# A change to a kernel

A Trainium2 kernel in raw Bass. Each change is traced through the code before it is run; then its result is given, and at the end why.

## The inputs

The reference program's inputs, by name, type and shape:

~~~text
L0_attn_hidden_states: float32 [2, 512, 256]
L0_attn_Wq: float32 [256, 256]
L0_attn_Wk: float32 [256, 64]
L0_attn_Wv: float32 [256, 64]
L0_attn_Wo: float32 [256, 256]
L0_ffn_w_gate_up: float32 [2048, 256]
L0_ffn_w_down: float32 [256, 1024]
L1_attn_W_in: float32 [768, 256]
L1_attn_b_in: float32 [768]
L1_attn_W_out: float32 [256, 256]
L1_attn_b_out: float32 [256]
L1_ffn_router_w: float32 [256, 8]
L1_ffn_gate_w: float32 [8, 256, 512]
L1_ffn_up_w: float32 [8, 256, 512]
L1_ffn_down_w: float32 [8, 512, 256]
~~~

## The kernel

This version passes the check below. Parts that the changes do not touch are left out, as marked.

~~~python
from contextlib import ExitStack
import numpy as np
import concourse.bass as bass
from concourse import mybir
ALU = mybir.AluOpType
ACT = mybir.ActivationFunctionType
F32 = mybir.dt.float32
BF16 = mybir.dt.bfloat16
F32R = mybir.dt.float32r
I32 = mybir.dt.int32
AX = mybir.AxisListType.X
P = 128
B, S, D = 2, 512, 256
TOK = B * S
NT = TOK // P
TB = S // P
KD = D // P
HEADS, KVH, HD = 16, 4, 16
GR = HEADS // KVH
QKH = HEADS + KVH
INTER = 1024
NI = INTER // P
E, EI = 8, 512
KE = EI // P
EW = 2 * KD * EI + KE * D
MT = TOK // P + E - 1
SLOTS = MT * P
SPLIT = 3
WARM_UP = 14
ROWS_WARM, TILE_WARM, SUM_WARM = 14, 10, 0
NSTACK = 6
KS = NSTACK * HD
KM = KS + SPLIT
RW = D + 4
TOKEN_COL, PROB_COL = D, D + 1
XR = TOK // P
FIRST_EXPERTS = 3
SURE = TOK // P
VW = 32
QK_AT = 8192 + 2048 + NI * S
WGU_AT = 4096
LN_EPS = 1e-5
UNITS = B * KVH
STEPS = UNITS * TB
ROT = D // 2
def const_columns():
    widths = [("ident", P), ("before", P), ("ones", P), ("cos0", TB * 8), ("sin0e", TB * 4), ("sin0o", TB * 4),
              ("cos1", TB * ROT), ("sin1e", TB * ROT // 2), ("sin1o", TB * ROT // 2),
              ("desc", E), ("full", NT), ("lower", E * E), ("tile_id", MT), ("token", NT)]
    at, out = 0, {}
    for name, w in widths:
        out[name] = (at, w)
        at += w
    return out, at
def constants():
    cols, width = const_columns()
    c = np.zeros((P, width), np.float32)
    def put(name, a):
        lo, w = cols[name]
        c[:, lo:lo + w] = np.asarray(a, np.float32).reshape(-1, w) if np.asarray(a).size != w else np.ravel(a)
    def angles(dim):
        inv = (np.float32(1.0) / np.float32(10000.0) ** (np.arange(0, dim, 2, dtype=np.float32) / np.float32(dim)))
        pos = np.arange(S, dtype=np.float32)
        f = (pos[:, None] * inv[None, :]).astype(np.float32)
        return f.reshape(TB, P, dim // 2).transpose(1, 0, 2)
# ... lines 66 to 74 left out
    put("cos1", np.repeat(np.cos(a), 2, axis=-1).reshape(P, -1))
    put("sin1e", -np.sin(a).reshape(P, -1))
    put("sin1o", np.sin(a).reshape(P, -1))
    e = np.arange(E)
    put("desc", E - e)
    put("full", np.arange(NT) * P)
    put("lower", (e[None, :] < e[:, None]).astype(np.float32).ravel())
    put("tile_id", np.arange(MT))
    put("token", p[:, None] + P * np.arange(NT)[None, :])
    return c
def empty_row():
    r = np.zeros((P, RW), np.float32)
    r.view(np.int32)[:, TOKEN_COL] = TOK
    return r
SCORES_OF = ((0, 4), (4, 9), (9, 13), (13, 16))
SLACK, AHEAD = 3, 16
class Clock:
    PE = {"prob": .22, "score": .22, "values": .9, "stack_T": .45, "gate": .65, "up": .65, "down": .43, "heads_norm": .43, "max_rows": .22,
          "attn_T": .43, "wo": 1.7, "wo_half": 1.7, "rows_T": .43, "logits": 3.4}
    AFTER = .07
    ROWS_MOVED = 3.7
    def __init__(self):
        self.now = {"pe": 0., "act": 0., "dve": 0.}
        self.done = {}
    def needs(self, item):
        kind = item[0]
        if kind == "prob":
            _, n, hh = item
            out = [("exp", GR * n + hh - 2)]
            return out + [("moved", n // TB)] if hh == 0 and n % TB == 0 else out
        if kind == "score":
            return [("max", item[1] - 2)]
        if kind == "values":
            return [("exp", GR * item[1] + GR - 1)] + ([("oTs", item[1] // TB - 1)] if item[1] % TB == 0 else [])
        if kind in ("gate", "up", "down"):
            bank = {"gate": "bank6", "up": "bank7"}.get(kind, "bank" + str(6 + item[1] % 2))
            return [(bank,)] if item[2] == 0 else []
        if kind == "heads_norm":
            return [("oTs", item[1]), ("misc",)]
        if kind == "max_rows":
            return [("parts", item[1]), ("misc",)]
        if kind in ("stack_T", "attn_T", "wo", "rows_T", "logits"):
            return [("misc",)]
        return []
    def start(self, item):
        return max([self.now["pe"]] + [self.done.get(k, 0.) for k in self.needs(item)])
    def other(self, engine, time, what, since=0.):
        self.now[engine] = max(self.now[engine], since + self.AFTER) + time
        self.done[what] = self.now[engine] + self.AFTER
    def run(self, item):
        kind = item[0]
        if kind in self.PE:
# ... lines 127 to 130 left out
        elif kind == "score":
            self.other("dve", .6, ("max", item[1]), t)
        elif kind == "gate" and item[2]:
            self.other("act", .48, ("tanh",), t)
        elif kind == "up":
            self.other("dve", .6, ("bank7",) if item[2] else ("bank6",), t if item[2] else self.done[("tanh",)])
        elif kind == "down" and item[2] == NI - 1:
            self.other("act", .27, ("tanh",), t)
# ... lines 139 to 146 left out
        elif kind in ("heads_norm", "wo"):
            self.other("dve", {"heads_norm": .8, "wo": 1.3}[kind], ("misc",), t)
        elif kind in ("stack_T", "attn_T", "rows_T", "logits"):
# ... lines 150 to 154 left out
        elif kind in ("slots", "norm_sums", "norm_root"):
            self.other("dve", {"slots": .55, "norm_sums": 1.2, "norm_root": .7}[kind], (kind,))
def attention_plan():
    fill = []
    for b in range(B):
        for i in range(NI):
            fill += [("gate", b * NI + i, k) for k in range(KD)] + [("up", b * NI + i, k) for k in range(KD)]
        for j in range(TB):
            fill += [("down", b * TB + j, i) for i in range(NI)]
    cost = {"gate": 3, "up": 3, "down": 2}
    total = sum(cost[f[0]] for f in fill)
    spent = 0
    after = {}
    def due(step, h, *stages):
        after.setdefault((step, h), []).extend(stages)
# ... lines 170 to 174 left out
    for c, where in enumerate(((1, 1), (2, 1), (3, 1), (4, 0), (5, 3), (6, 1), (7, 1), (8, 1), (9, 3), (10, 1))):
        due(*where, ("stack_T", 1, c))
    due(8, 0, ("round", 1, 0))
    due(8, 3, ("round", 1, 1))
# ... lines 179 to 184 left out
    last = B - 1
# ... lines 186 to 188 left out
    end = [("heads_out", UNITS - 1), qkv1[0], ("heads_norm", UNITS - 1), qkv1[1], ("routing_start",), ("attn_T", last, 1), qkv1[2],
           ("wo", last, 0), ("norm_sums", last, 0), ("wo", last, 1), ("norm_sums", last, 1),
           *[("norm_root", last, stage) for stage in range(4)], ("norm_apply", last), *qkv1[3:],
           ("rows_T", last, 0), ("rows_T", last, 1), ("rope1", 0), ("logits", last)]
    plan = []
    def emit():
        nonlocal spent
        f = fill.pop(0)
        spent += cost[f[0]]
        plan.append(f)
        if f[0] == "up":
            plan.append(("gated", f[1]) if f[2] == 0 else ("hidden", f[1]))
        return plan[-1]
    def early(n):
        for _ in range(n):
            emit()
    early(2 * KD)
    plan += [("stack_T", 0, c) for c in (8, 0, 1, 9, 2, 3, 4, 5, 6, 7)]
    later = []
    for m in range(16):
        plan.append(("score", m))
        if m % 2:
            if emit()[0] in ("gated", "hidden"):
                later.append(plan.pop())
    plan += [("max_parts", 0)] + later[:2] + [("max_rows", 0)] + later[2:]
    early(4)
    start = spent
    clock = Clock()
    def put(item, pace):
        while fill and (spent < pace - SLACK or spent < pace + AHEAD and clock.start(item) > clock.now["pe"] + 0.1
                        and clock.start(fill[0]) < clock.start(item) - 0.1):
            clock.run(fill[0])
            emit()
        clock.run(item)
        plan.append(item)
    for n in range(STEPS):
        u, t = divmod(n, TB)
        due_from, due_to = (16 * ((n + 1) // TB + 1) + m for m in SCORES_OF[(n + 1) % TB])
        scores = [("score", m) for m in range(due_from, due_to) if m < 16 * UNITS]
        if n == 0:
            scores = [("score", 16 + m) for m in range(SCORES_OF[1][1])]
        for hh in range(GR):
            pace = start + (total - start) * (GR * n + hh + 1) / (GR * STEPS)
            items = [("prob", n, hh)]
            if hh == 1 and n > 0:
                items.append(("values", n - 1))
            cut = -(-len(scores) // (GR - hh))
            items += scores[:cut]
            scores = scores[cut:]
            if u + 1 < UNITS and (t, hh) == (TB - 1, 0):
                items.append(("max_rows", u + 1))
            if u + 1 < UNITS and (t, hh) == (TB - 2, 2):
                items.append(("max_parts", u + 1))
            for item in items + after.pop((n, hh), []):
                put(item, pace)
    while fill:
        emit()
    plan += [("values", STEPS - 1)] + end
    assert not after
    assert not fill
    return plan
def side_work(i):
    return {0: [("norm", 1)], 1: [("sum", 1)], 2: [("branch", 2)], 3: [("branch", 3)]}.get(i, [])
def two_gated_blocks(nc, x_in, wqkv_in, wo_in, wgu_in, wdn_in, win_in, bin_in, wout_in, bout_in,
                     router_in, experts_in, const_in, empty_in, out):
    cols, cwidth = const_columns()
    plan = attention_plan()
    early_c = cols["cos1"][0]
    xs_dram = nc.dram_tensor("slot_rows", (SLOTS, RW), F32, kind="Internal").ap()
    y_dram = nc.dram_tensor("expert_results", (TOK, D), F32, kind="Internal").ap()
    with ExitStack() as ctx:
        def sb(name, shape, dt=F32):
            return ctx.enter_context(nc.sbuf_tensor(name, shape, dt))
        def sem(name):
            return ctx.enter_context(nc.semaphore(name))
        def two_views(name, shape, parts):
            with nc.sbuf_tensor(name, shape, F32) as whole:
                pass
            assert sum(words for words, _ in parts) == int(np.prod(shape[1:]))
            return [whole] + [sb(f"{name}_{n}", [P, words], dt) for n, (words, dt) in enumerate(parts)]
# ... lines 269 to 299 left out
        def slot_row(i, lo=0, hi=RW):
            a = i % XR
            if a < 3:
                return xs[:, a, lo:hi]
            return late[:, (a - 3) * RW + lo:(a - 3) * RW + hi]
        def const(name):
            lo, w = cols[name]
            return cst[:, lo:lo + w]
        def before_tile(level, shift=0):
            at_ = 14 * E * level + (4 - shift) * E
            return tanh_g[:, 1, at_:at_ + NT * E + E]
# ... lines 311 to 315 left out
        def in_experts(words):
            at[0] += words
            assert at[0] <= E * EW
            return Wm[:, at[0] - words:at[0]]
# ... lines 320 to 347 left out
        def w_high(k, lo, hi):
            if (k, lo // INTER) == (KD - 1, 1):
                return w_high_rest[:, lo - INTER:hi - INTER]
            return w_high_words[:, 2 * INTER * k + lo:2 * INTER * k + hi]
        def w_low(k, lo, hi):
            return w_low_words[:, 2 * INTER * k + lo:2 * INTER * k + hi]
        def x_high(b, k):
            return (x_high1 if b else x_high0)[:, S * k:S * k + S]
        def x_low(b, k):
            return x_low_words[:, TOK * k + S * b:TOK * k + S * b + S]
        weight_pieces = [(k, INTER * half) for half in range(2) for k in range(KD)]
        ps = ctx.enter_context(nc.psum_tensor("ps", [P, 8, 512], F32))
# ... lines 360 to 362 left out
        names = ("acol_psum acol_ready act_step attn_T_ready branch_free branch_psum branch_ready const_loaded "
# ... lines 364 to 369 left out
                 "up_free up_ready v_copied values_done vone wdn_loaded wgu_loaded wo_loaded wo_ready "
                 "wqkv_loaded wsc_ready x1_part xnT_psum xnT_ready xsT_ready xs_T y_half y_ready y_tanh ").split()
        s = {n: sem(n) for n in names}
        row_sem = [sem(f"max_rows_moved{a}") for a in range(2)]
# ... lines 374 to 379 left out
        def score_at(m):
            u, r = divmod(m, 16)
            return u // KVH, u % KVH, r // TB, r % TB
# ... lines 383 to 387 left out
        end_use = {it: n for n, it in enumerate(end_bank)}
        for it in plan:
            if it in end_bank:
                continue
            if it[0] in ("gate", "up") and it[2] == 0:
                b_ = (2 if it[1] == 2 else 6) + int(it[0] == "up")
            elif it[0] == "down" and it[2] == 0:
                b_ = 6 + it[1] % 2
            elif it[0] in ("max_rows", "heads_norm", "attn_T", "wo", "rows_T", "logits") or it[:2] == ("stack_T", 1):
                misc_use[it] = len(misc_use)
                continue
            else:
                continue
            bank_use[it[:2]] = (b_, uses[b_])
            uses[b_] += 1
        def place(it):
            if it in end_bank:
                return ps[:, end_bank[it], :], s["end_free"], end_use[it] + 1
            return misc, s["misc_free"], misc_use[it] + 1
        branch_bank = (7, 6, 7, 7)
        q_bank = (0, 1, 2, 5)
        def biased(j):
            return j + 1 if j < 1 else j
        def qkv1_bank(j):
            lo = 6 if j % 2 == 0 else 3
            return ps[:, lo:lo + 2, :]
        free_sem = {2: s["early_gate_free"], 3: s["early_up_free"], 6: s["gate_free"], 7: s["up_free"]}
        stack_order = [it[2] for it in plan if it[:2] == ("stack_T", 0)]
        stack_bank = (4, 5, 2, 3)
        def stacked(b, c, n):
            src = ps[0:KS, stack_bank[n % 4] if b == 0 else 5, :].bitcast(BF16)
            dst = qs[0:KS, b, 2 * c:2 * c + 2, :] if c < 8 else ks[0:KS, b, 2 * c - 16:2 * c - 14, :]
            return src, dst
        def tiles_from(eng, n_tiles, i, tile, drain):
            if i == MT:
                drain(i)
                return
            with eng.If(n_tiles > i):
                tile(i)
                tiles_from(eng, n_tiles, i + 1, tile, drain)
            with eng.Else():
                drain(i)
        def place_in_stack(a, h0=0, h1=QKH):
            return stack.rearrange("p (j h) c -> p j h c", j=TB)[:, :, h0:h1, HD * a:HD * a + HD]
        def prepare(b, stage, eng, ops, chain):
# ... lines 433 to 453 left out
            elif stage == 1:
                if b:
                    eng.wait_ge(s["stack_T"], 10 * b)
                ops.tensor_copy(slot(0), rows).then_inc(s["first_part"], 1)
                eng.wait_ge(s["first_part"], b + 1)
# ... lines 459 to 481 left out
        def key_norms(b, eng, ops, chain):
            eng.wait_ge(s["ksum_sq"], b + 1)
            chain(ops.tensor_scalar_max(st1[:, 0, TB * b:TB * b + TB], st1[:, 3, TB * b:TB * b + TB], 1e-24))
            for stage in range(4):
                inverse_root(TB * b, TB * b + TB, stage, ops, chain)
        @block.sync
        def _(sp):
# ... lines 489 to 499 left out
            for u in range(UNITS):
                b, g = divmod(u, KVH)
                sp.wait_ge(s["misc_free"], misc_use[("max_rows", u)] + 1)
                for part in range(SPLIT):
                    sp.dma_start(qs[KS + part:KS + part + 1, b, GR * g:GR * g + GR, :],
# ... lines 505 to 508 left out
            def expert_here(e):
                sp.wait_ge(exp_loaded[e], 16)
                sp.sem_inc(s["experts_here"], 1)
            def load_rows(i):
                sp.dma_start(slot_row(i), xs_dram[P * i:P * i + P, :]).then_inc(x_sem[i % XR], 16)
# ... lines 514 to 529 left out
            def reload_rows(i):
                if i + XR < MT:
                    sp.wait_ge(s["xs_T"], i + 1)
                    sp.wait_ge(y_store[i % 2], 16 * (i // 2 + 1))
                    load_rows(i + XR)
# ... lines 535 to 548 left out
        def _(pool):
# ... lines 550 to 555 left out
            def lower_weights(piece):
                k, lo = weight_pieces[piece]
                pool.wait_ge(s["w_high_ready"], piece + 1)
                w = wgu[:, k, lo:lo + INTER]
                nc.gpsimd.tensor_tensor(w_low(k, lo, lo + INTER), w, w_high(k, lo, lo + INTER).bitcast(F32), ALU.subtract).then_inc(s["w_low_ready"], 1)
            def lower_rows(b):
                for k in range(KD):
                    pool.wait_ge(s["x_high_ready"], KD * b + k + 1)
                    pool.wait_ge(s["qkv_psum"], TB * (b + 1))
                    xk = xnT[:, k, S * b:S * b + S]
                    nc.gpsimd.tensor_tensor(x_low(b, k), xk, x_high(b, k).bitcast(F32), ALU.subtract).then_inc(s["x_low_ready"], 1)
# ... lines 567 to 572 left out
            def chain(ins):
                steps[0] += 1
                ins.then_inc(s["pool_step"], 1)
                pool.wait_ge(s["pool_step"], steps[0])
# ... lines 577 to 579 left out
            def key_times_value(b):
                pool.wait_ge(s["rope_q"], b + 1)
                nc.gpsimd.tensor_tensor(kv[:, TB * b:TB * b + TB, :], qkv1[b][:, :, D:2 * D], qkv1[b][:, :, 2 * D:3 * D], ALU.mult
                                        ).then_inc(s["kv_ready"], 1)
# ... lines 584 to 598 left out
            def store(i):
                pool.wait_ge(s["y_ready"], i + 1)
                nc.gpsimd.indirect_dma_start(
                    out=y_dram[:, :], out_offset=bass.IndirectOffsetOnAxis(ap=slot_row(i, TOKEN_COL, TOKEN_COL + 1).bitcast(I32), axis=0),
                    in_=ysb[:, i % 2, :], in_offset=None, bounds_check=TOK - 1, oob_is_err=False).then_inc(y_store[i % 2], 16)
            def all_stored(n):
                for a in range(2):
                    pool.wait_ge(y_store[a], 16 * ((n + 1 - a) // 2))
                pool.sem_inc(s["results_stored"], 1)
# ... lines 608 to 617 left out
        def _(act):
            steps = [0]
            def chain(ins):
                steps[0] += 1
                ins.then_inc(s["act_step"], 1)
                act.wait_ge(s["act_step"], steps[0])
            def apply_norm(b):
                act.wait_ge(s["std_ready"], B + b + 1)
                act.wait_ge(s["up_ready"], NI)
                for j in range(TB * b, TB * b + TB):
                    nc.scalar.activation(xn[:, j, 0:D], x[:, j, :], ACT.Identity, scale=st1[:, 4, j:j + 1], bias=st1[:, 5, j:j + 1]
                                         ).then_inc(s["rows_norm"], 1)
            for k in range(KD):
                act.wait_ge(s["xnT_psum"], k + 1)
                nc.scalar.activation(xnT[:, k, 0:S], ps[:, k, :], ACT.Copy).then_inc(s["xnT_ready"], 1)
            def projections(b):
                lo = 4 - 4 * b
                act.wait_ge(s["qkv_psum"], TB * (b + 1))
                for c in range(2):
                    nc.scalar.activation(qk[:, TB * b + 2 * c:TB * b + 2 * c + 2, :], ps[:, lo + 2 * c:lo + 2 * c + 2, 0:QKH * HD],
                                         ACT.Copy).then_inc(s["qk_copied"], 1)
                nc.scalar.activation(vaug[:, TB * b:TB * b + TB, :, 0:HD],
                                     ps[:, lo:lo + TB, QKH * HD:QKH * HD + KVH * HD].rearrange("p j (g c) -> p j g c", g=KVH),
                                     ACT.Copy).then_inc(s["v_copied"], 1)
            def round_weights(piece):
                k, lo = weight_pieces[piece]
                nc.scalar.activation(w_high(k, lo, lo + INTER), wgu[:, k, lo:lo + INTER], ACT.Copy).then_inc(s["w_high_ready"], 1)
            def round_rows(b, k):
                act.wait_ge(s["xnT_ready"], KD * (b + 1))
                nc.scalar.activation(x_high(b, k), xnT[:, k, S * b:S * b + S], ACT.Copy).then_inc(s["x_high_ready"], 1)
            act.wait_ge(s["wgu_loaded"], 16)
# ... lines 649 to 660 left out
            def key_squares(b):
                for j in range(TB * b, TB * b + TB):
                    act.wait_ge(s["rope_q"], b + 1)
                    chain(nc.scalar.activation(squares, qkv1[b][:, j % TB, D:2 * D], ACT.Square, accum_out=st1[:, 2, j:j + 1]))
                nc.scalar.activation(st1[:, 3, TB * b:TB * b + TB], st1[:, 2, TB * b:TB * b + TB], ACT.Copy).then_inc(s["ksum_sq"], 1)
            for it in plan:
                kind = it[0]
                if kind == "qkv1" and it[1:] == (1, 2):
                    act.wait_ge(s["qkv1_psum"], 2)
                    act.wait_ge(s["stack_T"], 10 * B)
                    nc.scalar.activation(qkv1[0][:, 1, :], qkv1_bank(1).rearrange("p a n -> p (a n)")[:, 0:3 * D], ACT.Copy
                                         ).then_inc(s["qkv1_copied"], 1)
                elif kind == "round":
                    act.wait_ge(s["parts_done"], 1)
                    round_rows(*it[1:])
                elif kind == "prob":
                    _, n, hh = it
                    act.wait_ge(s["prob_ready"], 4 * n + hh + 1)
                    if n >= 2 and hh == 0:
                        act.wait_ge(s["values_done"], n - 1)
                    nc.scalar.activation(probs[:, n % 2, hh, :], ps[:, 2 + hh % 2, :], ACT.Exp,
                                         scale=float(HD) ** -0.5).then_inc(s["exp_done"], 1)
                elif kind == "stack_T":
                    _, b, c = it
                    n = stack_order.index(c) if b == 0 else 10 + c
                    if b or n % 2 == 0:
                        src, dst = stacked(b, c, n)
                        act.wait_ge(s["stack_T"], n + 1)
                        nc.scalar.activation(dst, src.rearrange("p (h s) -> p h s", h=2), ACT.Copy
                                             ).then_inc(s["misc_free" if b else "stack_copied"], 1)
                elif kind == "norm_apply" and it[1] < B - 1:
                    apply_norm(it[1])
                elif kind == "rows_T":
                    _, b, k = it
                    bank, read, _ = place(it)
                    act.wait_ge(s["rows_T"], KD * b + k + 1)
                    nc.scalar.activation(xnT[:, k, S * b:S * b + S], bank, ACT.Copy).then_inc(read, 1)
                elif kind == "logits":
                    b = it[1]
                    bank, read, _ = place(it)
                    act.wait_ge(s["logits"], b + 1)
                    nc.scalar.activation(small[:, 0, 32 * b:32 * b + 32], bank[:, 0:32], ACT.Exp, scale=-1.0).then_inc(read, 1)
                elif kind == "gate" and it[2] == KD - 1:
                    c = it[1]
                    act.wait_ge(s["gate_ready"], c + 1)
                    if c >= 2:
                        bk, n = bank_use[("gate", c - 2)]
                        act.wait_ge(free_sem[bk], n + 1)
                    nc.scalar.activation(tanh_g[:, c % 2, :], ps[:, bank_use[("gate", c)][0], :], ACT.Tanh, scale=0.5).then_inc(s["tanh_done"], 1)
                elif kind == "down" and it[2] == NI - 1:
                    j = it[1]
# ... lines 712 to 716 left out
                    nc.scalar.activation(gated[:, j % 2, 0:D], ps[:, 6 + j % 2, 0:D], ACT.Tanh, scale=0.25).then_inc(s["down_tanh"], 1)
                elif kind == "max_rows":
                    u = it[1]
                    act.wait_ge(s["mrow_psum"], u + 1)
# ... lines 721 to 730 left out
            def q_copy(n):
                b, k = divmod(n, KD)
                act.wait_ge(s["qT_psum"], n + 1)
                nc.scalar.activation(xnT[:, k, S * b:S * b + S], ps[:, q_bank[n], :], ACT.Copy).then_inc(s["qT_ready"], 1)
            def xsT_copy(i):
                act.wait_ge(s["xs_T"], i + 1)
                if i >= 2:
                    act.wait_ge(s["e_up"], i - 1)
                nc.scalar.activation(xsT[:, i % 2, :], ps[:, 4, 0:D], ACT.Copy).then_inc(s["xsT_ready"], 1)
            def hmT_copy(i):
                act.wait_ge(s["hm_T"], i + 1)
                if i >= 2:
                    act.wait_ge(s["e_down"], i - 1)
                nc.scalar.activation(hmT[:, i % 2, :], ps[:, 5, :], ACT.Copy).then_inc(s["hmT_ready"], 1)
            def result_tanh(k):
                act.wait_ge(s["y_half"], k + 1)
                if k:
                    act.wait_ge(s["y_ready"], k)
                nc.scalar.activation(ytanh, ysb[:, k % 2, :], ACT.Tanh).then_inc(s["y_tanh"], 1)
            def tile(i):
                act.wait_ge(s["e_gate"], i + 1)
                if i >= 2:
                    act.wait_ge(s["e_h"], i - 1)
                nc.scalar.activation(tanh_g[:, i % 2, :], ps[:, i % 2, :], ACT.Tanh, scale=0.5).then_inc(s["e_tanh"], 1)
                if i:
                    hmT_copy(i - 1)
                if i + 1 < MT:
                    xsT_copy(i + 1)
                if i:
                    result_tanh(i - 1)
            def rest(i):
                hmT_copy(i - 1)
                result_tanh(i - 1)
# ... lines 764 to 773 left out
        def _(dve):
            steps = [0]
            def chain(ins):
                steps[0] += 1
                ins.then_inc(s["dve_step"], 1)
                dve.wait_ge(s["dve_step"], steps[0])
            def norm_sums(j0, j1):
                for j in range(j0, j1):
                    last = nc.vector.bn_stats(bn[:, j, :], x[:, j, :])
                chain(last)
                for j in range(j0, j1):
                    last = nc.vector.bn_aggr(mv[:, j, :], bn[:, j, :])
                chain(last)
            def norm_root(b, stage):
                j0, j1 = TB * b, TB * b + TB
                if stage == 0:
                    chain(nc.vector.tensor_scalar_add(st1[:, 0, j0:j1], mv[:, j0:j1, 1], LN_EPS))
                inverse_root(j0, j1, stage, nc.vector, chain)
                if stage == 3:
                    nc.vector.scalar_tensor_tensor(st1[:, 5, j0:j1], mv[:, j0:j1, 0], -1.0, st1[:, 4, j0:j1], ALU.mult, ALU.mult
                                                   ).then_inc(s["std_ready"], 1)
            def apply_norm(layer, b):
                dve.wait_ge(s["std_ready"], B * layer + b + 1)
                for j in range(TB * b, TB * b + TB):
                    nc.vector.tensor_scalar(xn[:, j, 0:D], x[:, j, :], st1[:, 4, j:j + 1], st1[:, 5, j:j + 1], ALU.mult, ALU.add
                                            ).then_inc(s["rows_norm"], 1)
# ... lines 800 to 807 left out
            for k in range(KD):
                dve.wait_ge(s["xnT_psum"], KD + k + 1)
                nc.vector.tensor_copy(xnT[:, k, S:2 * S], ps[:, KD + k, :]).then_inc(s["xnT_ready"], 1)
            def qkv1_bias(j):
                dve.wait_ge(s["qkv1_psum"], j + 1)
                if j == 0:
                    dve.wait_ge(s["stack_T"], 10 * B)
                nc.vector.tensor_tensor(qkv1[j // TB][:, j % TB, :], qkv1_bank(j).rearrange("p a n -> p (a n)")[:, 0:3 * D], bin_b, ALU.add
                                        ).then_inc(s["qkv1_ready"], 1)
# ... lines 817 to 834 left out
            for stage in range(4):
                prepare(0, stage, dve, nc.vector, chain)
            nc.vector.tensor_copy(place_in_stack(5, 0, HEADS), place_in_stack(1, 0, HEADS)).then_inc(s["slots_copied"], 1)
            for it in plan:
                kind = it[0]
                if kind == "score":
                    m = it[1]
                    b, g, hh, t = score_at(m)
                    dve.wait_ge(s["score_ready"], m + 1)
                    if m % 16 == 0 and m:
                        dve.wait_ge(s["mparts_ready"], m // 16)
                    nc.vector.tensor_reduce(nmax[:, 4 * t + hh:4 * t + hh + 1], ps[:, m % 2, :], AX, ALU.max,
                                            negate=True).then_inc(s["max_done"], 1)
                elif kind == "stack_T" and it[1] == 0:
                    n = stack_order.index(it[2])
                    if n % 2:
                        src, dst = stacked(0, it[2], n)
                        dve.wait_ge(s["stack_T"], n + 1)
                        nc.vector.tensor_copy(dst, src.rearrange("p (h s) -> p h s", h=2)).then_inc(s["stack_copied2"], 1)
                elif kind == "slots":
                    to, of = it[1:]
                    dve.wait_ge(s["parts_in"], B)
                    nc.vector.tensor_copy(place_in_stack(to, 0, HEADS), place_in_stack(of, 0, HEADS)).then_inc(s["slots_copied"], 1)
                elif kind == "norm_sums":
                    _, b, c = it
                    dve.wait_ge(s["x1_part"], TB // 2 * b + c + 1)
                    norm_sums(TB * b + 2 * c, TB * b + 2 * c + 2)
                elif kind == "norm_root":
                    norm_root(it[1], it[2])
                elif kind == "norm_apply" and it[1] == B - 1:
                    apply_norm(1, it[1])
                elif kind == "max_parts":
                    u = it[1]
                    dve.wait_ge(s["max_done"], 16 * (u + 1))
# ... lines 869 to 876 left out
                elif kind == "gated":
                    c = it[1]
                    bk, n = bank_use[("gate", c)]
                    b, i = divmod(c, NI)
                    dve.wait_ge(s["tanh_done"], c + 1)
# ... lines 882 to 885 left out
                elif kind == "hidden":
                    c = it[1]
                    b, i = divmod(c, NI)
                    bk, n = bank_use[("gate", c)]
                    dve.wait_ge(free_sem[bk], n + 1)
                    dve.wait_ge(s["up_ready"], c + 1)
# ... lines 892 to 993 left out
            def sum_tiles(b):
                dve.wait_ge(s["kv_ready"], b + 1)
                j0 = TB * b
                chain(nc.vector.tensor_scalar_mul(kv[:, j0, :], kv[:, j0, :], st1[:, 4, j0:j0 + 1]))
                for j in range(j0 + 1, j0 + TB):
                    ins = nc.vector.scalar_tensor_tensor(kv[:, j0, :], kv[:, j, :], st1[:, 4, j:j + 1], kv[:, j0, :], ALU.mult, ALU.add)
                    if j < j0 + TB - 1:
                        chain(ins)
                ins.then_inc(s["kv_summed"], 1)
            def scaled_output(b):
                dve.wait_ge(s["acol_psum"], b + 1)
                nc.vector.tensor_copy(acol[:, KD * b:KD * b + KD], ps[:, 7 if b else 5, 0:KD]).then_inc(s["acol_ready"], 1)
                dve.wait_ge(s["acol_ready"], b + 1)
                for k in range(KD):
                    nc.vector.tensor_scalar_mul(wsc[:, b, k, :], wout[:, k, :], acol[:, KD * b + k:KD * b + k + 1]).then_inc(s["wsc_ready"], 1)
            def branch(c):
                two = lambda a: a[:, 2 * c:2 * c + 2, 0:D]
                bank = ps[:, branch_bank[c], :].rearrange("p (j n) -> p j n", j=2)
                dve.wait_ge(s["branch_psum"], c + 1)
                nc.vector.tensor_tensor(two(gx), bank, bout_b.rearrange("p (o n) -> p o n", o=1).to_broadcast([P, 2, D]), ALU.add
                                        ).then_inc(s["branch_free"], 1)
                dve.wait_ge(s["branch_free"], c + 1)
                nc.vector.tensor_tensor(two(gx), two(gx), two(xn), ALU.add).then_inc(s["branch_ready"], 1)
# ... lines 1017 to 1025 left out
            def result(k):
                dve.wait_ge(s["e_down"], k + 1)
                if k >= 2:
                    dve.wait_ge(y_store[k % 2], 16 * (k // 2))
                nc.vector.tensor_scalar_mul(ysb[:, k % 2, :], ps[:, 6, 0:D], slot_row(k, PROB_COL, PROB_COL + 1)).then_inc(s["y_half"], 1)
                dve.wait_ge(s["y_tanh"], k + 1)
                nc.vector.scalar_tensor_tensor(ysb[:, k % 2, :], ytanh, 1.0, ysb[:, k % 2, :], ALU.add, ALU.mult).then_inc(s["y_ready"], 1)
            def tile(i):
                dve.wait_ge(s["e_tanh"], i + 1)
                if i >= 2:
                    dve.wait_ge(s["hm_T"], i - 1)
                nc.vector.scalar_tensor_tensor(gated[:, i % 2, :], tanh_g[:, i % 2, :], 1.0, ps[:, i % 2, :], ALU.add, ALU.mult
                                               ).then_inc(s["e_gated"], 1)
                dve.wait_ge(s["e_gated"], i + 1)
                dve.wait_ge(s["e_up"], i + 1)
                nc.vector.tensor_tensor(hm[:, i % 2, :], gated[:, i % 2, :], ps[:, 2 + i % 2, :], ALU.mult).then_inc(s["e_h"], 1)
                if i:
                    result(i - 1)
# ... lines 1044 to 1055 left out
            def total(q):
                if q == NT // 2 - 1:
                    dve.wait_ge(s["product_ready"], 1)
                else:
                    dve.wait_ge(s["product_done"], q + 1)
                nc.vector.tensor_tensor(x[:, 2 * q:2 * q + 2, :], ya[:, 2 * q:2 * q + 2, :], x[:, 2 * q:2 * q + 2, :], ALU.add
                                        ).then_inc(s["out_ready"], 1)
# ... lines 1063 to 1069 left out
            total(NT // 2 - 1)
        @block.tensor
        def _(pe):
            def keep_warm(n, bank):
                for _ in range(n):
                    nc.tensor.transpose(ps[:, bank, 0:P], ident, ident)
            pe.wait_ge(s["const_loaded"], 16)
            keep_warm(WARM_UP, 7)
            for b in range(B):
                for t in range(TB):
                    pe.wait_ge(s["rows_norm"], TB * b + t + 1)
                    for k in range(KD):
                        last = nc.tensor.transpose(ps[:, KD * b + k, P * t:P * t + P], xn[:, TB * b + t, P * k:P * k + P], ident)
                        if t == TB - 1:
                            last.then_inc(s["xnT_psum"], 1)
                pe.wait_ge(s["xnT_ready"], KD * (b + 1))
                if b == 0:
                    pe.wait_ge(s["wqkv_loaded"], 16)
                for t in range(TB):
                    j = TB * b + t
                    for k in range(KD):
                        last = nc.tensor.matmul(ps[:, 4 - 4 * b + t, 0:384], xnT[:, k, P * j:P * j + P], wqkv[:, k, :],
                                                start=k == 0, stop=k == KD - 1)
                    last.then_inc(s["qkv_psum"], 1)
            pe.wait_ge(s["qk_copied"], 2)
            pe.wait_ge(s["v_copied"], 1)
            pe.wait_ge(s["wgu_loaded"], 16)
            pe.wait_ge(s["identb_ready"], 1)
            def misc_bank(it):
                if misc_use.get(it):
                    pe.wait_ge(s["misc_free"], misc_use[it])
            def wo_product(b, c, a, k, bank):
                at_ = P * (2 * c + a)
                return nc.tensor.matmul(bank[:, D * a:D * a + D], anT[:, k, at_:at_ + P], wo[:, k, :],
                                        start=k == 0 and a == 0, stop=k == KD - 1 and a == 1)
            def qkv(j, part):
                bank = qkv1_bank(j)
                if part:
                    pass
# ... lines 1109 to 1115 left out
                elif j == 3:
                    pe.wait_ge(s["qkv1_copied"], 1)
                else:
                    pe.wait_ge(s["qkv1_ready"], biased(j - 2))
                for lo, hi, a, k in (((0, 512, 0, 0),), ((0, 512, 0, 1),), ((512, 768, 1, 0), (512, 768, 1, 1)))[part]:
                    last = nc.tensor.matmul(bank[:, a, 0:hi - lo], xnT[:, k, P * j:P * j + P], win[:, k, lo:hi],
                                            start=k == 0, stop=k == KD - 1)
                if part == 2:
                    last.then_inc(s["qkv1_psum"], 1)
            for it in plan:
                kind = it[0]
                if kind == "stack_T":
                    _, b, c = it
                    n = stack_order.index(c) if b == 0 else 10 + c
                    if b == 0 and n == 0 or b and c == 0:
                        pe.wait_ge(s["parts_done"], b + 1)
                        pe.wait_ge(s["slots_copied"], 3 * (b + 1))
                    if b:
                        misc_bank(it)
                    elif n >= 4:
                        pe.wait_ge(s["stack_copied2" if n % 2 else "stack_copied"], (n - 4) // 2 + 1)
                    elif n == 2:
                        pe.wait_ge(s["qk_copied"], 2 * B)
                        pe.wait_ge(s["v_copied"], B)
                    src, _ = stacked(b, c, n)
                    for a in range(2):
                        for t in range(TB):
                            at_ = (a * TB + t) * P
                            last = nc.tensor.transpose(src[:, at_:at_ + P], stack[:, QKH * t + 2 * c + a, :], identb[:])
                    last.then_inc(s["stack_T"], 1)
                elif kind == "rows_T":
                    _, b, k = it
                    bank = place(it)[0]
                    pe.wait_ge(s["rows_norm"], NT + TB * (b + 1))
                    misc_bank(it)
                    for t in range(TB):
# ... lines 1152 to 1156 left out
                        pe.wait_ge(s["late_loaded"], 32)
                    bank = place(it)[0]
                    if bank is misc:
                        pe.wait_ge(*place(("rows_T", b, KD - 1))[1:])
                    for k in range(KD):
                        pe.wait_ge(*place(("rows_T", b, k))[1:])
                        for t in range(TB):
                            j = TB * b + t
                            last = nc.tensor.matmul(bank[:, E * t:E * t + E], xnT[:, k, P * j:P * j + P], router[:, k, :],
                                                    start=k == 0 and t == 0, stop=k == KD - 1 and t == TB - 1)
                    last.then_inc(s["logits"], 1)
                elif kind == "score":
                    m = it[1]
                    b, g, hh, t = score_at(m)
                    if m == 0:
                        pe.wait_ge(s["stack_copied"], 5)
                        pe.wait_ge(s["stack_copied2"], 5)
                        pe.wait_ge(s["vone"], 3)
                    if m == 16 * KVH:
                        pe.wait_ge(s["misc_free"], misc_use[("stack_T", 1, 9)] + 1)
                    if m >= 2:
                        pe.wait_ge(s["max_done"], m - 1)
                    nc.tensor.matmul(ps[:, m % 2, :], qs[0:KS, b, GR * g + hh, P * t:P * t + P], ks[0:KS, b, g, :],
                                     start=True, stop=True).then_inc(s["score_ready"], 1)
                elif kind == "max_rows":
                    u = it[1]
                    pe.wait_ge(s["mparts_ready"], u + 1)
                    misc_bank(it)
                    for t in range(TB):
                        last = nc.tensor.transpose(miscb[0:SPLIT * GR, P * t:P * t + P],
                                                   mparts[:, t, :, :].rearrange("p a h -> p (a h)"), identb[:])
                    last.then_inc(s["mrow_psum"], 1)
                elif kind == "prob":
                    _, n, hh = it
# ... lines 1191 to 1219 left out
                elif kind == "attn_T":
                    _, b, k = it
                    bank = place(it)[0]
                    g = (KVH // KD) * (k + 1) - 1 if b == B - 1 else KVH - 1
                    pe.wait_ge(s["misc_free"], misc_use[("heads_norm", KVH * b + g)] + 1)
                    misc_bank(it)
# ... lines 1226 to 1235 left out
                elif kind == "wo":
                    _, b, c = it
                    pe.wait_ge(*place(("attn_T", b, KD - 1))[1:])
                    pe.wait_ge(s["wo_loaded"], 16)
                    misc_bank(it)
                    for a in range(2):
                        for k in range(1 if b == B - 1 else 0, KD):
                            last = wo_product(b, c, a, k, place(it)[0])
                    last.then_inc(s["wo_ready"], 1)
                elif kind == "qkv1":
                    qkv(it[1], it[2])
                elif kind in ("gate", "up"):
                    _, c, k = it
                    b, i = divmod(c, NI)
                    bk, n = bank_use[(kind, c)]
                    if k == 0 and n:
                        pe.wait_ge(free_sem[bk], n)
                    half = int(kind == "up")
                    if c == 0:
                        pe.wait_ge(s["w_low_ready"], weight_pieces.index((k, INTER * half)) + 1)
                    if i == 0:
                        pe.wait_ge(s["x_low_ready"], KD * b + k + 1)
                    col = P * i + INTER * half
                    w_parts = [w_high(k, col, col + P), w_low(k, col, col + P)]
                    x_parts = [x_high(b, k), x_low(b, k)]
                    for n_, (w_, x_) in enumerate(((0, 0), (0, 1), (1, 0))):
                        ins = nc.tensor.matmul(ps[:, bk, :], w_parts[w_], x_parts[x_], start=k == 0 and n_ == 0, stop=k == KD - 1 and n_ == 2)
                    if k == KD - 1:
                        ins.then_inc(s[kind + "_ready"], 1)
                elif kind == "down":
                    _, j, i = it
# ... lines 1267 to 1278 left out
            def whole_qkv(j):
                for part in range(3):
                    qkv(j, part)
# ... lines 1282 to 1284 left out
            nc.tensor.matmul(ps[:, 5, 0:NT * E + E], const("before"), onehot, start=True, stop=False)
            nc.tensor.matmul(ps[:, 5, 0:NT * E + E], const("ones"), before_tile(3), start=False, stop=True).then_inc(s["counts"], 1)
            whole_qkv(TB + 2)
            def rows_T(i):
                pe.wait_ge(x_sem[i % XR], 16 * (i // XR + 1))
                if i:
                    pe.wait_ge(s["xsT_ready"], i)
                for k in range(KD):
                    last = nc.tensor.transpose(ps[:, 4, P * k:P * k + P], slot_row(i, P * k, P * k + P), ident)
                last.then_inc(s["xs_T"], 1)
            def hidden_T(i):
                pe.wait_ge(s["e_h"], i + 1)
                if i:
                    pe.wait_ge(s["hmT_ready"], i)
                for k in range(KE):
                    last = nc.tensor.transpose(ps[:, 5, P * k:P * k + P], hm[:, i % 2, P * k:P * k + P], ident)
                last.then_inc(s["hm_T"], 1)
            def down(i):
                pe.wait_ge(s["hmT_ready"], i + 1)
                if i:
                    pe.wait_ge(s["y_half"], i)
                else:
                    pe.wait_ge(s["branch_free"], 2)
                for k in range(KE):
                    last = nc.tensor.matmul(ps[:, 6, 0:D], hmT[:, i % 2, P * k:P * k + P],
                                            Wm[:, bass.ds(base[i] + 2 * KD * EI + D * k, D)], start=k == 0, stop=k == KE - 1)
                last.then_inc(s["e_down"], 1)
# ... lines 1312 to 1335 left out
            def q_T(n):
                b, k = divmod(n, KD)
                pe.wait_ge(s["rope_q"], b + 1)
                if n == B * KD - 1:
                    pe.wait_ge(s["acol_ready"], 1)
                for t in range(TB):
                    last = nc.tensor.transpose(ps[:, q_bank[n], P * t:P * t + P], qkv1[b][:, t, P * k:P * k + P], ident)
                last.then_inc(s["qT_psum"], 1)
            def token_sum(b):
                if b:
                    pe.wait_ge(s["branch_free"], 1)
                pe.wait_ge(s["kv_summed"], b + 1)
                for k in range(KD):
                    last = nc.tensor.matmul(ps[:, 7 if b else 5, k:k + 1], kv[:, TB * b, P * k:P * k + P], const("ones")[:, 0:1],
                                            start=True, stop=True)
                last.then_inc(s["acol_psum"], 1)
            def branch(c):
                pe.wait_ge(s["wsc_ready"], KD * (2 * c // TB + 1))
                pe.wait_ge(s["qT_ready"], KD * (2 * c // TB + 1))
                if c >= 2:
                    pe.wait_ge(s["branch_free"], c)
                for a in range(2):
                    j = 2 * c + a
                    for k in range(KD):
                        last = nc.tensor.matmul(ps[:, branch_bank[c], D * a:D * a + D], xnT[:, k, P * j:P * j + P], wsc[:, j // TB, k, :],
                                                start=k == 0, stop=k == KD - 1)
                last.then_inc(s["branch_psum"], 1)
# ... lines 1363 to 1386 left out
            def rest(i):
                hidden_T(i - 1)
                down(i - 1)
            tiles_from(pe, n_tiles, SURE, tile, rest)
def kernel(**inputs):
    import concourse.bacc as bacc
    from concourse.bass_utils import run_bass_kernel_spmd
    def deep(w):
        w = np.asarray(w)
        return np.ascontiguousarray(w.reshape(w.shape[0] // P, P, w.shape[1]).transpose(1, 0, 2))
# ... lines 1397 to 1415 left out
    args = [nc.dram_tensor(f"in_{n}", v.shape, mybir.dt.from_np(v.dtype), kind="ExternalInput").ap() for n, v in arrays.items()]
    out = nc.dram_tensor("out_x", (P, NT, D), F32, kind="ExternalOutput").ap()
# ... lines 1418 to 1422 left out
~~~

## The check

Each version is built for the chip and then run in the instruction-level simulator with its race detector on. The run must end, and the outputs must be finite and agree with the reference within bounds. A version can fail by a data race, a semaphore race, a deadlock, NaN or inf, wrong values, a read of memory that it has not written, or a refusal by the build. The simulator fills memory that was never written with NaN and refuses most reads of bytes that still belong to an earlier tile. The race detector takes semaphore waits and drains, with what follows from them, as order. Queue order serves between TensorE's matmuls and transposes, except in the row-tile case below; on another engine it does not order a compute instruction's write after an earlier compute instruction's read, whatever the distance. It also counts as data races, when nothing orders them, two engines on one PSUM bank and 32-partition quadrant, reads included; two matmuls from different row tiles of one tiling mode into one bank and quadrant; and two Pool instructions in which different Q7 cores both read or both write the same 16 partitions, the cores being counted from each operand's start partition. A wait on an engine's compute instruction covers its earlier compute instructions. Most reads of SBUF or PSUM bytes last written under another tensor's name are refused, padding included.

## Change 1, to the kernel above

~~~diff
--- before.py
+++ after.py
@@ -87,6 +87,7 @@
     r.view(np.int32)[:, TOKEN_COL] = TOK
     return r
 SCORES_OF = ((0, 4), (4, 9), (9, 13), (13, 16))
+STACK_ORDER = (8, 0, 1, 9, 2, 3, 4, 5, 6, 7)
 SLACK, AHEAD = 3, 16
 class Clock:
     PE = {"prob": .22, "score": .22, "values": .9, "stack_T": .45, "gate": .65, "up": .65, "down": .43, "heads_norm": .43, "max_rows": .22,
@@ -203,14 +204,20 @@
         for _ in range(n):
             emit()
     early(2 * KD)
-    plan += [("stack_T", 0, c) for c in (8, 0, 1, 9, 2, 3, 4, 5, 6, 7)]
+    stacks = [("stack_T", 0, c) for c in STACK_ORDER]
+    plan += stacks[:3]
     later = []
     for m in range(16):
         plan.append(("score", m))
-        if m % 2:
+        if m in (0, 1, 3, 4, 6, 7, 9):
+            plan.append(stacks[3 + (0, 1, 3, 4, 6, 7, 9).index(m)])
+        elif m in (2, 5, 8, 10, 12, 14):
             if emit()[0] in ("gated", "hidden"):
                 later.append(plan.pop())
-    plan += [("max_parts", 0)] + later[:2] + [("max_rows", 0)] + later[2:]
+    plan += [("max_parts", 0)] + later
+    early(1)
+    plan += [("max_rows", 0)]
+    early(1)
     early(4)
     start = spent
     clock = Clock()
@@ -412,7 +419,11 @@
             lo = 6 if j % 2 == 0 else 3
             return ps[:, lo:lo + 2, :]
         free_sem = {2: s["early_gate_free"], 3: s["early_up_free"], 6: s["gate_free"], 7: s["up_free"]}
-        stack_order = [it[2] for it in plan if it[:2] == ("stack_T", 0)]
+        stack_order = list(STACK_ORDER)
+        def stack_copy(n):
+            if n in (1, 2):
+                return s["stack_copied2"], n
+            return s["stack_copied"], n + 1 if n < 1 else n - 1
         stack_bank = (4, 5, 2, 3)
         def stacked(b, c, n):
             src = ps[0:KS, stack_bank[n % 4] if b == 0 else 5, :].bitcast(BF16)
@@ -683,7 +694,7 @@
                 elif kind == "stack_T":
                     _, b, c = it
                     n = stack_order.index(c) if b == 0 else 10 + c
-                    if b or n % 2 == 0:
+                    if b or n not in (1, 2):
                         src, dst = stacked(b, c, n)
                         act.wait_ge(s["stack_T"], n + 1)
                         nc.scalar.activation(dst, src.rearrange("p (h s) -> p h s", h=2), ACT.Copy
@@ -847,7 +858,7 @@
                                             negate=True).then_inc(s["max_done"], 1)
                 elif kind == "stack_T" and it[1] == 0:
                     n = stack_order.index(it[2])
-                    if n % 2:
+                    if n in (1, 2):
                         src, dst = stacked(0, it[2], n)
                         dve.wait_ge(s["stack_T"], n + 1)
                         nc.vector.tensor_copy(dst, src.rearrange("p (h s) -> p h s", h=2)).then_inc(s["stack_copied2"], 1)
@@ -1082,15 +1093,16 @@
                         last = nc.tensor.transpose(ps[:, KD * b + k, P * t:P * t + P], xn[:, TB * b + t, P * k:P * k + P], ident)
                         if t == TB - 1:
                             last.then_inc(s["xnT_psum"], 1)
-                pe.wait_ge(s["xnT_ready"], KD * (b + 1))
                 if b == 0:
                     pe.wait_ge(s["wqkv_loaded"], 16)
-                for t in range(TB):
-                    j = TB * b + t
-                    for k in range(KD):
+                for k in range(KD):
+                    pe.wait_ge(s["xnT_ready"], KD * b + k + 1)
+                    for t in range(TB):
+                        j = TB * b + t
                         last = nc.tensor.matmul(ps[:, 4 - 4 * b + t, 0:384], xnT[:, k, P * j:P * j + P], wqkv[:, k, :],
                                                 start=k == 0, stop=k == KD - 1)
-                    last.then_inc(s["qkv_psum"], 1)
+                        if k == KD - 1:
+                            last.then_inc(s["qkv_psum"], 1)
             pe.wait_ge(s["qk_copied"], 2)
             pe.wait_ge(s["v_copied"], 1)
             pe.wait_ge(s["wgu_loaded"], 16)
@@ -1133,7 +1145,7 @@
                     if b:
                         misc_bank(it)
                     elif n >= 4:
-                        pe.wait_ge(s["stack_copied2" if n % 2 else "stack_copied"], (n - 4) // 2 + 1)
+                        pe.wait_ge(*stack_copy(n - 4))
                     elif n == 2:
                         pe.wait_ge(s["qk_copied"], 2 * B)
                         pe.wait_ge(s["v_copied"], B)
@@ -1169,9 +1181,11 @@
                     m = it[1]
                     b, g, hh, t = score_at(m)
                     if m == 0:
-                        pe.wait_ge(s["stack_copied"], 5)
-                        pe.wait_ge(s["stack_copied2"], 5)
+                        for n in range(3):
+                            pe.wait_ge(*stack_copy(n))
                         pe.wait_ge(s["vone"], 3)
+                    if m == 16:
+                        pe.wait_ge(*stack_copy(9))
                     if m == 16 * KVH:
                         pe.wait_ge(s["misc_free"], misc_use[("stack_T", 1, 9)] + 1)
                     if m >= 2:
@@ -1248,6 +1262,8 @@
                     _, c, k = it
                     b, i = divmod(c, NI)
                     bk, n = bank_use[(kind, c)]
+                    if (kind, c) == ("gate", 2) and k == 0:
+                        pe.wait_ge(*stack_copy(9))
                     if k == 0 and n:
                         pe.wait_ge(free_sem[bk], n)
                     half = int(kind == "up")
~~~

### Trace

1. Hunks, in order.
   - `STACK_ORDER` is a new constant of ten entries.
   - `attention_plan` puts three `stack_T` items first, spreads the other seven between scores, and moves `emit`, `later` and `max_rows`.
   - `stack_order` becomes the constant. `stack_copy(n)` maps a copy to a semaphore and value.
   - On ACT, the stack copies become all n except 1 and 2. On DVE they become n = 1, 2. These touch `stack_copied` and `stack_copied2`, banks 4, 5, 2, 3, and `qs`/`ks`.
   - On PE, the QKV loop is turned to k outside and t inside, with waits on `xnT_ready` per k. It touches banks 0-7 and `qkv_psum`.
   - On PE, the `stack_T` bank wait goes through `stack_copy(n - 4)`.
   - On PE, score 0 waits for copies 0, 1 and 2, and score 16 waits for copy 9.
   - On PE, gate 2 at k = 0 waits for copy 9.

2. Plan, run by hand.
   - `early(4)` emits gate 0 (k = 0, 1) and up 0 (k = 0, 1). Stacks n = 0, 1, 2 follow.
   - In the score loop, n = 3..9 come after m = 0, 1, 3, 4, 6, 7, 9.
   - Emits come after m = 2, 5, 8, 10, 12, 14: gate 1 twice, up 1 twice, gate 2 twice.
   - `later` receives gated 1 and hidden 1, because `emit` returns the last appended item.
   - After `max_parts`, one emit gives up 2 k = 0, then `max_rows`, then up 2 k = 1.
   - The old plan made 8 + 4 emits and the new one makes 6 + 1 + 1 + 4, so `start` keeps its value.

3. Is the copy numbering right? ACT performs n = 0, 3, 4, ..., 9, counting 1, 2, 3, ..., 8. `n + 1 if n < 1 else n - 1` gives 1 for n = 0, 2 for n = 3 and 8 for n = 9. DVE gives 1 and 2 for n = 1, 2. All agree, and each semaphore has one incrementing engine for b = 0, since b = 1 uses `misc_free`.

4. Are the stack banks reused safely? `stack_bank[n % 4]` is 4, 5, 2, 3. Item n = 4 (bank 4) waits for ACT value 1, n = 5 (bank 5) for DVE value 1, n = 6 (bank 2) for DVE value 2, n = 7 (bank 3) for ACT value 2, and n = 9 (bank 5) for copy 5, ACT value 4. Each is the copy that last read that bank. Closed by `pe.wait_ge(*stack_copy(n - 4))`.

5. Do scores read written data? Score 0..15 has g = 0 and needs `qs` heads 0-3 (c = 0, 1) and `ks` head 0 (c = 8). Those are n = 1, 2, 0, the three waited for. Score 16 waits for ACT value 8 (n = 9), after which every ACT copy is complete. Closed.

6. Does gate 2 in bank 2, or up 2 in bank 3, meet an unfinished stack copy? Gate 2 comes after m = 12 and waits for ACT value 8, which covers n = 6 (bank 2), n = 7 (bank 3), n = 8 (bank 4) and n = 9 (bank 5). DVE's copy n = 2 was awaited before item n = 6. The same wait precedes `max_rows`, so the removed wait at score 0 is made up for there. Closed.

7. Can the new interleaving hang? Tanh for gate 2 waits for the gate bank of c = 0, freed by gated 0, which stands before the stacks in DVE's plan. Up 1 needs bank 7 freed by hidden 0, also early. Gated 1 and hidden 1 follow the sixteen maxima, and up 1 needs neither of them. Tanh for gate 1 needs only `gate_ready` 2. No cycle in the printed lines.

8. The QKV loop for b = 0. Transposes fill banks `KD * b + k` = 0 and 1. ACT copies them, giving `xnT_ready` 1 and 2. The matmuls write banks `4 - 4 * b + t` = 4, 5, 6, 7, disjoint from 0 and 1. With t inside, each accumulation group has its own bank, so a `start` in one bank leaves the others alone. `qkv_psum` rises four times at k = 1, the last contribution to each bank. Closed.

9. Can the per-k wait be met by another engine's increment? For b = 0 the values are 1 and 2, from ACT. DVE's increments wait for `xnT_psum` of `KD + k + 1` = 3 and 4, which come from b = 1 transposes, issued after PE waited for `xnT_ready` 2. So 3 and 4 come only from DVE, in order. No semaphore race.

10. The QKV loop for b = 1. Transposes fill banks 2 and 3: `ps[:, KD * b + k, ...]` with k = 0, 1. DVE copies with `nc.vector.tensor_copy(xnT[:, k, S:2 * S], ps[:, KD + k, :])`: k = 0 reads bank 2 and sets `xnT_ready` to 3; k = 1 reads bank 3 and sets it to 4. The matmuls now write banks `4 - 4 + t` = 0, 1, 2, 3.
    Trip k = 0: `pe.wait_ge(s["xnT_ready"], KD * b + k + 1)` waits for 3. Then t = 0 writes bank 0, t = 1 bank 1, t = 2 bank 2 and t = 3 bank 3, columns 0:384, with `start=True`.
    Banks 0 and 1 are free (ACT's copies were awaited with value 2). Bank 2 is free at value 3. Is bank 3 free? Its reader is DVE's k = 1 copy, which signals 4.

11. Does something else order that copy before the t = 3 matmul? Between the wait for 3 and the matmul no wait stands; `wqkv_loaded` is waited for only at b = 0. A wait on DVE's first copy covers DVE's earlier instructions, not its next one. PE next waits for 4 only at the k = 1 trip, after the four k = 0 matmuls have been issued. The old wait, `KD * (b + 1)` = 4, was the ordering that has gone. DVE reads all 512 columns of bank 3 on 128 partitions, so the matmul overlaps it in bytes and in every quadrant. The Trainium skill's PSUM page says a TensorE write against a VectorE read in one bank and quadrant is a collision that the hardware does not arbitrate, with wrong data for the reader. The overwrite could also destroy transposed k = 1 rows before they are copied.

12. Left-out lines 800 to 807 stand before the printed DVE copies; they cannot make PE wait for the second copy. The pair is unordered on any schedule, whether or not the simulated times overlap.

13. Weighing: the stack and score hunks close. The b = 1 QKV trip leaves DVE's read of bank 3 and PE's write of bank 3 unordered, and it is met early, before the attention plan starts. The race detector is expected to report this before wrong values could be compared. Forecast: a data race on PSUM bank 3.

Verdict before the run: it fails with a data race (chance of passing: 3 in 100).

### Result

The version failed with a data race.

~~~text
PsumBankConflict: PSUM bank conflict (core 0): PE WRITE(ps) and the earlier DVE READ(ps) both use PSUM bank 3, partitions 0-31, and nothing orders them: the earlier instruction is DVE instruction #51 and engine PE is only synchronized with DVE instructions through #50.
Prior Instruction I-1306 : DVE TensorCopy wait:S[xnT_psum]>=4 out=[dt.float32@xnT_set+1536:[[2048, 128], [1, 512]]] in=[dt.float32@ps_set+1536:[[4096, 128], [1, 512]]]  update:S[xnT_ready]++1
Current Instruction I-2397 :  PE Matmult out=[dt.float32@ps_set+1536:[[4096, 128], [1, 384]]] in=[dt.float32@wl0_set:[[1280, 128], [1, 384]], dt.float32@xnT_set+896:[[2048, 128], [1, 128]]] start_tensor_calc=True stop_tensor_calc=False tile_size=(128, 128) tile_position=(0, 0) 
~~~

## Trying a fix

Steps 10 and 11 found it. DVE instruction #51 is the k = 1 `tensor_copy` behind `xnT_psum` >= 4; the Matmult into bank 3 (`ps_set+1536`) is b = 1, k = 0, t = 3. The per-k wait covers DVE only through #50; this matmul needs `xnT_ready` at 4.

~~~diff
--- before.py
+++ after.py
@@ -1100,4 +1100,6 @@
                     for t in range(TB):
                         j = TB * b + t
+                        if b and k == 0 and t == TB - 1:
+                            pe.wait_ge(s["xnT_ready"], KD * B)
                         last = nc.tensor.matmul(ps[:, 4 - 4 * b + t, 0:384], xnT[:, k, P * j:P * j + P], wqkv[:, k, :],
                                                 start=k == 0, stop=k == KD - 1)
~~~

The wait for 4 orders DVE's bank 3 copy before the only k = 0 matmul that writes bank 3; banks 0 to 2 are already covered by values 2 and 3. The copy needs only `xnT_psum` 4, issued earlier by PE, so no hang arises, and no count changes. The remaining risk is a fault in the stack and score hunks that this early race hid, perhaps in a left-out line; their printed waits appear to close. Chance of passing: 87 in 100.

The patched version passed the check.

The pass confirms that the wait for 4 orders DVE's bank 3 copy before the k = 0, t = 3 matmul; the patched version was not run on a chip. The patch cures the fault. It gives up only the overlap of that one matmul with the second copy: t = 0 to 2 still start at 3, and the k = 1 trip, which PE issues next, waits for 4 in any case. No run tested the stack and score hunks alone.

## Why change 1 failed

The rule that decides the case is the check's own: two engines on one PSUM bank and 32-partition quadrant need an order between them, reads included. A wait for a count covers the increments up to that count, and the read of bank 3 signals one later than the count that the k = 0 trip asks for.

Before the change, `pe.wait_ge(s["xnT_ready"], KD * (b + 1))` stood in front of all the matmuls of a trip and covered both copies.

On a chip (not run) nothing orders the pair either. By the Trainium skill's page "PSUM — Partial Sum Buffer", two engines on one bank and quadrant are not arbitrated, and the write could also replace rows not yet copied.

The trace in hindsight. Steps 10 and 11 decided it, and they hold: the run reported the pair that they name, and the forecast of step 13 came true. The result settles that nothing else ordered the two. Step 7 closes its no-cycle claim on printed lines only, and the bodies of `gated` and `hidden` are partly left out. The patched version keeps the stack and score hunks and ran to its end, which supports steps 3 to 7.

To carry over. When one wait for several copies is split per k and the loop over output banks moves inside, check every bank the first trip writes against the source banks still being read, for each b separately. Here b = 0 was disjoint and b = 1 was not.
